# A change to a kernel

A Trainium2 kernel in raw Bass. Each change is traced through the code before it is run; then its result is given, and at the end why.

## The inputs

From the reference program:

~~~python
kernel_name = 'mk_gnn_ffn_d1_gnn_r32_e16d57'
~~~

The reference program's inputs, by name, type and shape:

~~~text
x: float32 [3125, 256]
src: int32 [53125]
dst: int32 [53125]
edge_attr_4: float32 [53125, 4]
L0_gnn_mlp_w: float32 [5, 512, 256]
L0_gnn_mlp_b: float32 [5, 256]
L0_gnn_ew1: float32 [5, 1, 128]
L0_gnn_ew2: float32 [5, 3, 128]
L0_gnn_bn_g: float32 [5, 256]
L0_gnn_bn_b: float32 [5, 256]
L0_ffn_Wg: float32 [256, 8]
L0_ffn_bg: float32 [8]
L0_ffn_bias: float32 [8]
L0_ffn_W1: float32 [8, 256, 512]
L0_ffn_b1: float32 [8, 512]
L0_ffn_W2: float32 [8, 512, 256]
L0_ffn_b2: float32 [8, 256]
~~~

## The kernel

This version passes the check below. Parts that the changes do not touch are left out, as marked.

~~~python
import concourse.bass as bass
from concourse import mybir
from contextlib import ExitStack
F32 = mybir.dt.float32
I32 = mybir.dt.int32
U32 = mybir.dt.uint32
I16 = mybir.dt.int16
U8 = mybir.dt.uint8
BF16 = mybir.dt.bfloat16
F16 = mybir.dt.float16
F8 = mybir.dt.float8e4
SIZE = {F32: 4, I32: 4, U32: 4, I16: 2, U8: 1, BF16: 2, F16: 2, F8: 1}
# ... lines 13 to 15 left out
N = 3125
D = 256
E = 53125
L = 5
P = 125
NT = N // P
H = D // 128
CH = 128
NCH = 416
NB = 4
CB = NCH // NB
U = 8
W = 50
NW = (N + W - 1) // W
LANES = NW + NT
# ... lines 31 to 33 left out
NCHP = NCH + U
DST_PAD = 3500
FIELDS = 5
GROUPS = (NT + FIELDS - 1) // FIELDS
assert GROUPS * FIELDS == NT
GW = GROUPS * W
# ... lines 40 to 45 stand in the diff
BIG = 1000.0
CQ = 500
COLS = [(q, min(CQ, N - q)) for q in range(0, N, CQ)]
NQ = len(COLS)
PARTS = 3
K4 = PARTS * PARTS * 4
LN_EPS = 1e-5
BN_EPS = 1e-5
# ... lines 54 to 59 stand in the diff
F = 512
FK = F // 128
TT = 128
J = (2 * N + NE * (TT - 1)) // TT
XB = 4
assert J % XB == 0
def gnn_ffn_program(nc, x, src, dst, edge_attr, mlp_w, mlp_b, ew1, ew2, bn_g, bn_b,
                    wg, bg, gbias, w1, b1, w2, b2, out):
    ctx = ExitStack()
    with ctx:
        base = (nc.sbuf_base + 31) // 32 * 32
        class Region:
            def __init__(self, start):
                self.at = start
            def __call__(self, name, shape, dt):
                n = SIZE[dt]
                for s in shape[1:]:
                    n *= s
                t = nc.alloc_sbuf_tensor_at(name, shape, dt, offset=base + self.at)
                self.at = (self.at + n + 31) // 32 * 32
                assert base + self.at <= nc.sbuf_usable_end, name
                return t
        def sem(name):
            return ctx.enter_context(nc.semaphore(name))
        bank = [ctx.enter_context(nc.psum_tensor(f"bank{i}", [128, 512], F32)) for i in range(8)]
        keep = Region(0)
        at = keep("at", [P, NT * N], F8)
        hT_at = keep.at
        hT = keep("hT", [128, H, N], F32)
        dinvB_at = keep.at
        dinvB = keep("dinvB", [128, N], F32)
        s4T = keep("s4T", [K4, N], BF16)
        keep.at = (dinvB_at + 2 * 4 * N + 31) // 32 * 32
        maskK = keep("maskK", [K4, PARTS], F32)
        ident = keep("ident", [128, 128], F32)
# ... lines 95 to 104 left out
        w_at = r.at
# ... lines 106 to 110 left out
        r.at = max(r.at, (w_at + NCHP * 12 * SIZE[BF16] + 31) // 32 * 32)
# ... lines 112 to 118 left out
        cfi = r("cfi", [128, 2, H], I32)
        inv = r("inv", [128, H], F32)
# ... lines 121 to 157 stand in the diff
        r = Region(w_at)
        cnt1 = r("cnt1", [128, 2, U // 2, GW, 2], BF16)
        ohS = r("ohS", [128, 2, U // 2, 128, 2], BF16)
        assert r.at <= w_end
# ... lines 162 to 171 left out
        powI = r("powI", [128, NCH], I32)
        cmm = r("cmm", [CB, 2, NB], F32)
        cmmB = r("cmmB", [CB, 2 * NB, LANES], F32)
# ... lines 175 to 189 left out
        xin = r("xin", [P, NT, D], F32)
        s4r_at = r.at
        s4r = r("s4r", [12, NW * W], F32)
        s16 = r("s16", [128, NCH], I16)
        iotaT2 = r("iotaT2", [128, NT, 2], I16)
        xrs = r("xrs", [P, NT], F32)
# ... lines 196 to 202 stand in the diff
        ohL = r("ohL", [128, 2, HB // 2, P, 2], BF16)
        ohG = r("ohG", [128, 2, HB // 2, NT, 2], BF16)
        dtile = r("dtile", [128, NCH], I16)
        dplace = r("dplace", [128, NCH], I16)
        iotaL = r("iotaL", [128, P, 2], I16)
        deg = r("deg", [NT, P], F32)
        deg1 = r("deg1", [NT, P], F32)
        dsd = r("dsd", [NT, P], F32)
        dt1 = r("dt1", [NT, P], F32)
        drem = r("drem", [P, 2, NT], F32)
# ... lines 213 to 218 stand in the diff
        s4K = r("s4K", [P, NT, K4], F32)
        s4s = r("s4s", [P, NT, 4], F32)
# ... lines 221 to 230 left out
        after = r.at
# ... lines 232 to 281 left out
        after = r.at
# ... lines 283 to 304 left out
        dinv_dram = nc.dram_tensor("dinv_dram", (N,), F32, kind="Internal").ap()
        m_dram = nc.dram_tensor("m_dram", (N, 2 * D), F16, kind="Internal").ap()
        sl_dram = nc.dram_tensor("sl_dram", (NCH * CH,), I16, kind="Internal").ap()
        s_mem = sem("s_mem")
        s_src = sem("s_src")
        s_dst = sem("s_dst")
        s_ea = sem("s_ea")
# ... lines 312 to 322 stand in the diff
        s_dv = sem("s_dv")
        s_po = sem("s_po")
        s_var = sem("s_var")
        s_std = sem("s_std")
        s_xn = sem("s_xn")
        s_xT = sem("s_xT")
        s_xTe = sem("s_xTe")
        s_hist = sem("s_hist")
# ... lines 331 to 356 stand in the diff
        s_s4r = sem("s_s4r")
        s_s4t = sem("s_s4t")
# ... lines 359 to 383 left out
        s_gr = [[sem(f"s_gr{l}_{j}") for j in range(U // 2)] for l in range(L)]
# ... lines 385 to 390 left out
        s_apart = sem("s_apart")
# ... lines 392 to 435 left out
        def tail_dmas(sp, tile, dram, width, s):
            full = (NB - 1) * CB * CH
            last = (CB - 1) * CH
            sp.dma_start(tile[:, 0:NB - 1, :], dram[0:full * width].rearrange("(b p e) -> p b e", b=NB - 1, p=CB)).then_inc(s, 16)
            sp.wait_ge(s_mem, 1)
            sp.dma_start(tile[0:CB - 1, NB - 1, :], dram[full * width:(full + last) * width].rearrange("(p e) -> p e", p=CB - 1)).then_inc(s, 16)
            rest = E - full - last
            sp.dma_start(tile[CB - 1:CB, NB - 1, 0:rest * width], dram[(full + last) * width:E * width].rearrange("(p e) -> p e", p=1)).then_inc(s, 16)
# ... lines 444 to 447 left out
        def chunk_of(first, i):
            return nc.s_assert_within(first + U * i, 0, NCH - 1, skip_runtime_bounds_check_because="a window's turns start before its last chunk")
        def first_chunk(eng, w):
            return eng.value_load(rng[0:1, bass.ds(w, 1)], min_val=0, max_val=MAX_FIRST)
        def turns(eng, w):
            return eng.value_load(rng[0:1, bass.ds(LANES + w, 1)], min_val=1, max_val=MAX_TURNS)
        def turns_before(eng, w, least=0):
            return eng.value_load(rng[0:1, bass.ds(2 * LANES + w, 1)], min_val=least, max_val=NW * MAX_TURNS)
# ... lines 456 to 468 left out
        def gather_pool(pool):
            pool.wait_ge(s_flag, 1)
            with pool.If(pool.value_load(flag[0:1, 0:1], min_val=0, max_val=1) == 1):
                total = all_turns(pool)
                for l in range(L):
# ... lines 474 to 478 left out
                    with pool.Fori(0, NT) as t:
                        first, mine, before = tile_turns(pool, t)
                        with pool.Fori(0, mine) as i:
                            n = pool.snap(l * total + before + i)
                            for j in range(U):
                                pool.wait_ge(s_gf, U * n + j + 1)
                                pool.tensor_copy(gix[:, j:j + 1], srcX[:, bass.ds(chunk_of(first, i) + j, 1)]).then_inc(s_ix, 1)
                                pool.wait_ge(s_ix, U * n + j + 1)
                                pool.sem_inc(s_apart, 1)
                                pool.indirect_dma_start(grow[:, j, :, :].rearrange("p k c -> p (k c)"), None, m_dram[:, :],
                                                        bass.IndirectOffsetOnAxis(ap=gix[:, j:j + 1], axis=0)).then_inc(s_gr[l][j // 2], 16)
                            for j in range(U // 2):
                                pool.wait_ge(s_gr[l][j], 32 * (before + i + 1))
                                pool.sem_inc(s_got, 2)
        def gather_dve(dve, l):
            total = all_turns(dve)
            if type(l) is int and l == 0:
                dve.sem_inc(s_gf, U)
                dve.sem_inc(s_ge, 1)
            dve.tensor_copy(iotaD[:, :], iotaD0[:, :]).then_inc(s_gi, 1)
            with dve.Fori(0, NT) as t:
                first, mine, before = tile_turns(dve, t)
                dve.wait_ge(s_gi, (NT + 1) * l + t + 1)
                dve.tensor_scalar(iotaD[:, :], iotaD[:, :], float(P), None, ALU.add).then_inc(s_gi, 1)
                dve.wait_ge(s_gi, (NT + 1) * l + t + 2)
                dve.sem_inc(s_apart, 1)
                with dve.Fori(0, mine) as i:
                    n = dve.snap(l * total + before + i)
                    c = chunk_of(first, i)
                    for j in range(U):
                        dve.wait_ge(s_gf, U * n + j + 1)
# ... lines 510 to 514 left out
        def gather_pe(pe, l):
            total = all_turns(pe)
            with pe.Fori(0, NT) as t:
                first, mine, before = tile_turns(pe, t)
# ... lines 519 to 534 left out
        def load_layer(sp, l):
            row = lambda a: a[bass.ds(l, 1), :]
# ... lines 537 to 548 left out
        def m_rows_act(act, base, normalise=None):
# ... lines 550 to 584 left out
            def step(ins):
                n[0] += 1
                ins.then_inc(s_ew, 1)
                dve.wait_ge(s_ew, base(EW_STEPS) + n[0])
# ... lines 589 to 660 left out
            def step(ins):
                count[0] += 1
                ins.then_inc(s_ls, 1)
                dve.wait_ge(s_ls, base(LAYER_STEPS) + count[0])
# ... lines 665 to 699 left out
        def normalise_act(act, prev, last_layer):
            def normalise(q):
# ... lines 702 to 704 left out
                for h in range(H):
                    last = act.activation(hT[:, h, a:a + w], hT[:, h, a:a + w], ACT.Identity if last_layer else ACT.Relu,
                                          bias=cf[:, 5, h:h + 1], scale=cf[:, 4, h:h + 1])
# ... lines 708 to 744 left out
        def experts_pool(pool, step):
# ... lines 746 to 755 left out
            def accumulate(j):
                before = pool.value_load(ts[0:1, j:j + 1], min_val=1, max_val=J + 1)
# ... lines 758 to 773 left out
        def experts_act(act):
# ... lines 775 to 799 left out
            def hidden(j, u):
                e = act.value_load(te[0:1, bass.ds(j, 1)], min_val=0, max_val=NE - 1)
                act.wait_ge(s_hT, j + 1)
                for k in range(FK):
                    last = act.activation(h1T[:, u, k, :], bank[4 + u][:, k * TT:(k + 1) * TT], ACT.Relu,
                                          bias=b1T[:, bass.ds(e, 1), k:k + 1].rearrange("p a b -> p (a b)"))
# ... lines 806 to 817 left out
        def experts_dve(dve, step, rounded, inverse_root):
# ... lines 819 to 882 left out
            dve.tensor_scalar(te[:, :], teF[:, :], float(NE - 1), None, ALU.min).then_inc(s_slot, 1)
# ... lines 884 to 886 left out
            for n in range(2):
                dve.tensor_tensor(idJ[:, n, :, 0, :], iotaJ[:, :].unsqueeze(1).to_broadcast([P, NT, J]),
                                  sltile[:, n, :].unsqueeze(2).to_broadcast([P, NT, J]), ALU.is_equal).then_inc(s_place, 1)
            for n in range(2):
                for k, (a, b) in enumerate(R_PIECES):
                    if n:
                        dve.wait_ge(s_idw, k + 1)
                    dve.tensor_tensor(ohR[:, a:b, :], iotaT[:, :].unsqueeze(1).to_broadcast([P, b - a, TT]),
                                      slplace[:, n, a:b].unsqueeze(2).to_broadcast([P, b - a, TT]), ALU.is_equal).then_inc(s_R, 1)
# ... lines 896 to 902 left out
            def result(j, u, k, free):
                e = dve.value_load(te[0:1, bass.ds(j, 1)], min_val=0, max_val=NE - 1)
                dve.wait_ge(s_y, j + 1)
                dve.tensor_tensor(ytt[:, u, :], bank[6 + u][:, 0:D], b2B[:, bass.ds(e, 1), :].rearrange("p a f -> p (a f)"), ALU.add).then_inc(s_yt, 1)
# ... lines 907 to 909 left out
                dve.tensor_scalar(ytb[:, k, :], ytt[:, u, :], wS[:, bass.ds(j, 1)], None, ALU.mult).then_inc(s_yb, 1)
# ... lines 911 to 923 left out
            before = J // XB - 2
            group(J // XB - 1, False, True)
        def experts_pe(pe):
# ... lines 927 to 989 left out
            def across(j, u):
                pe.wait_ge(s_h1c, j + 1)
                for k in range(FK):
                    last = pe.transpose(bank[4 + u][:, k * TT:(k + 1) * TT], h1[:, u, k * 128:(k + 1) * 128], ident[:, :])
                last.then_inc(s_hT, 1)
# ... lines 995 to 1023 left out
        def _(sp):
# ... lines 1025 to 1027 left out
            for lo, hi in SPANS:
                sp.dma_start(xin[lo:hi, :, :], node_rows(x, lo, hi)).then_inc(s_x, 16)
            sp.dma_start(wgs[:, :, :], wg.rearrange("(h p) e -> p h e", p=128)).then_inc(s_fw, 16)
            sp.dma_start(gbr[:, 0:1], bg.rearrange("(e a) -> e a", a=1)).then_inc(s_fw, 16)
            sp.dma_start(gbr[:, 1:2], gbias.rearrange("(e a) -> e a", a=1)).then_inc(s_fw, 16)
            sp.wait_ge(s_slC, 1)
            sp.dma_start(sl_dram.rearrange("(b p e) -> p b e", b=NB, p=CB), slC[:, :, :]).then_inc(s_sld, 16)
# ... lines 1035 to 1050 stand in the diff
            with sp.Fori(1, L) as l:
                sp.wait_ge(s_bn, l)
                load_layer(sp, l)
            experts_sp(sp)
        @block.gpsimd
        def _(pool):
            done = [0]
            def step(ins):
                done[0] += 1
                ins.then_inc(s_po, 1)
                pool.wait_ge(s_po, done[0])
            pool.memset(dstI[:, NB - 1, :], DST_PAD)
            pool.memset(srcI[:, NB - 1, :], 0)
            pool.memset(eaC[:, NB - 1, :], 0.0).then_inc(s_mem, 1)
            step(pool.memset(ident[:, :], 0.0))
            pool.affine_select(out=ident[:, :], in_=ident[:, :], compare_op=ALU.not_equal, fill=1.0, base=0,
                               pattern=[[-1, 128]], channel_multiplier=1)
            pool.memset(ones[:, :], 1.0).then_inc(s_mem, 1)
            pool.iota(cidx[:, :], pattern=[[1, NCH]], base=0, channel_multiplier=0, allow_small_or_imprecise_dtypes=True)
            pool.iota(lane[:, 0:1], pattern=[[0, 1]], base=0, channel_multiplier=1, allow_small_or_imprecise_dtypes=True)
            pool.iota(iotaP[:, :], pattern=[[0, 1]], base=0, channel_multiplier=1, allow_small_or_imprecise_dtypes=True)
            pool.iota(iotaL[:, :, :], pattern=[[1, P], [0, 2]], base=0, channel_multiplier=0)
# ... lines 1073 to 1082 stand in the diff
                               pattern=[[1, P]], channel_multiplier=-1)
            pool.iota(iota8[:, :], pattern=[[1, NE]], base=0, channel_multiplier=0, allow_small_or_imprecise_dtypes=True)
            pool.iota(iotaT[:, :], pattern=[[1, TT]], base=0, channel_multiplier=0, allow_small_or_imprecise_dtypes=True)
# ... lines 1086 to 1100 stand in the diff
        def _(dve):
            done = [0]
            def step(ins):
                done[0] += 1
                ins.then_inc(s_dv, 1)
                dve.wait_ge(s_dv, done[0])
# ... lines 1107 to 1116 left out
            dve.tensor_copy(dstC[:, :, :], dstI[:, :, :]).then_inc(s_edges, 1)
            dve.wait_ge(s_src, 48)
            dve.tensor_copy(srcC[:, :, :], srcI[:, :, :]).then_inc(s_edges, 1)
# ... lines 1120 to 1126 stand in the diff
            dve.scalar_tensor_tensor(slC[:, :, :].rearrange("p b e -> p (b e)"), tb[0:CB, :], float(-P), sc, ALU.mult, ALU.add).then_inc(s_slC, 1)
            dve.wait_ge(s_tp, 8)
            srcE = ta[:, 0:NCH]
            step(dve.memset(srcX[:, NCH:NCHP], 0))
            step(dve.tensor_copy(srcX[:, 0:NCH], bank[1][:, 0:NCH]))
# ... lines 1132 to 1139 stand in the diff
            step(dve.tensor_scalar(tg[:, :], dstE[:, 0:NCH], float(-(P // 2)), 1.0 / P, ALU.add, ALU.mult))
            rounded(srcE, tg[:, :], tg[:, :])
            step(dve.tensor_copy(dtile[:, :], srcE))
            step(dve.scalar_tensor_tensor(dplace[:, :], srcE, float(-P), dstE[:, 0:NCH], ALU.mult, ALU.add))
# ... lines 1144 to 1150 stand in the diff
            step(dve.scalar_tensor_tensor(key16[:, 0:NCH], tg[:, :], float(KEY), dstE[:, 0:NCH], ALU.mult, ALU.add))
# ... lines 1152 to 1158 stand in the diff
            rounded(rowK[:, 0:1], rowK[:, 0:1], rowK[:, 1:2])
            for a in range(PARTS):
                dve.tensor_scalar(maskK[:, a:a + 1], rowK[:, 0:1], float(a), None, ALU.is_equal)
# ... lines 1162 to 1169 left out
            dve.wait_ge(s_minmax, 2)
# ... lines 1171 to 1177 left out
            step(dve.tensor_scalar(lohi2[:, 0:1], lohi[:, 0:1], BIG, float(MAX_FIRST), ALU.add, ALU.min))
            step(dve.tensor_tensor(lohi[:, 1:2], lohi[:, 1:2], lohi2[:, 0:1], ALU.subtract))
# ... lines 1180 to 1186 stand in the diff
            for lanes in (slice(0, NW, 2), slice(1, NW, 2), slice(NW, LANES)):
                mine = rngf[:, 1, lanes]
                step(dve.tensor_tensor_scan(rngf[:, 2, lanes], ones[0:1, 0:mine.shape[1]], mine, 0.0, ALU.mult, ALU.add))
            step(dve.tensor_copy(rng[:, 3 * LANES:3 * LANES + 1], rngf[:, 2, LANES - 1:LANES]))
            dve.tensor_tensor(rng[:, 2 * LANES:3 * LANES], rngf[:, 2, :], rngf[:, 1, :], ALU.subtract).then_inc(s_rng, 1)
            def by_pairs(a, width):
                n = a.shape[1] // 2
                return a.rearrange("p (c k) -> p c k", k=2).unsqueeze(2).to_broadcast([128, n, width, 2])
            def to_all(a, n):
                return a.unsqueeze(1).to_broadcast([128, n, a.shape[1], 2])
            dve.wait_ge(s_rng, 1)
            for side in range(2):
# ... lines 1199 to 1205 stand in the diff
                    step(last)
                    for n in range(NT):
# ... lines 1208 to 1213 left out
                    dve.scalar_tensor_tensor(xsh[:, :], xmv[:, :, 0], -1.0, xrs[:, :], ALU.mult, ALU.mult).then_inc(s_xf, 1)
                if b >= 2:
                    dve.wait_ge(s_histf, b - 1)
                c = b * HB
                dve.tensor_tensor(ohG[:, b % 2, :, :, :], to_all(iotaT2[:, :, :], HB // 2), by_pairs(dtile[:, c:c + HB], NT), ALU.is_equal)
                dve.tensor_tensor(ohL[:, b % 2, :, :, :], to_all(iotaL[:, :, :], HB // 2), by_pairs(dplace[:, c:c + HB], P), ALU.is_equal).then_inc(s_hist, 1)
            dve.wait_ge(s_eaE, 4)
            dve.wait_ge(s_sld, 16)
            dve.tensor_tensor(ohM[:, :, :, :], to_all(iotaT2[:, :, :], NCH // 2), by_pairs(s16[:, :], NT), ALU.not_equal).then_inc(s_ohM, 1)
            dve.wait_ge(s_deg, 1)
            step(dve.tensor_copy(deg[:, :], bank[6][0:NT, 0:P]))
            step(dve.tensor_scalar(deg1[:, :], deg[:, :], 1.0, None, ALU.max))
            dve.sem_inc(s_var, 1)
# ... lines 1227 to 1233 stand in the diff
            step(dve.tensor_copy(dpart[:, 1, :], drem[:, 0, :]))
            step(dve.tensor_tensor(drem[:, 1, :], drem[:, 0, :], dpart[:, 1, :], ALU.subtract))
# ... lines 1236 to 1279 stand in the diff
                if u:
                    dve.wait_ge(s_at, u)
                dve.tensor_scalar(encB[:, 0, :], encI[:, u % 2, :], NIBBLES, None, ALU.bitwise_and)
                dve.tensor_scalar(encB[:, 1, :], encI[:, u % 2, :], 4, NIBBLES, ALU.logical_shift_right, ALU.bitwise_and).then_inc(s_nib, 1)
            def attribute_sums():
# ... lines 1285 to 1295 left out
                step(dve.tensor_tensor(s4P[:, :, :], s4s[:, :, :], s4h[:, 1, :, :], ALU.subtract))
                dve.tensor_copy(part[2], thrice(s4P[:, :, :])).then_inc(s_s4K, 1)
            dve.wait_ge(s_s4, NQ)
# ... lines 1299 to 1313 stand in the diff
                    nibbles(w // 2 - 1)
                if w == 5:
                    dve.wait_ge(s_dBd, 32)
# ... lines 1317 to 1326 left out
            dve.tensor_scalar(flag[:, :], bank[0][0:1, 0:1], float(E), None, ALU.not_equal).then_inc(s_flag, 1)
# ... lines 1328 to 1342 left out
        def _(act):
            for j in range(4):
                act.wait_ge(s_tp, 9 + j)
                act.activation(eaE[:, :, j], bank[2 + j][:, 0:NCH], ACT.Copy).then_inc(s_eaE, 1)
# ... lines 1347 to 1362 stand in the diff
                act.activation(s4r[:, a:a + width], bank[S4_BANKS[q % 2]][0:12, 0:width], ACT.Copy).then_inc(s_s4r, 1)
            for u in range(PAIRS + 1):
                if u < PAIRS:
# ... lines 1366 to 1368 left out
                    act.activation(encI[:, u % 2, :], bank[u % 2][0:P, 0:GROUPS * PW], ACT.Copy).then_inc(s_enc, 1)
# ... lines 1370 to 1383 left out
                if 4 <= u < 4 + NQ:
# ... lines 1385 to 1387 left out
                    act.activation(s4T[:, a:a + w], bank[S4_BANKS[q % 2]][0:K4, 0:w], ACT.Copy).then_inc(s_s4Te, 1)
# ... lines 1389 to 1401 left out
        def _(pe):
            pe.wait_ge(s_mem, 2)
            for n, tile in enumerate((dstC, srcC)):
# ... lines 1405 to 1411 stand in the diff
                last.then_inc(s_minmax, 1)
# ... lines 1413 to 1432 stand in the diff
                    pe.wait_ge(s_xTe, t - 1)
# ... lines 1434 to 1441 stand in the diff
            for b in range(NLB):
                pe.wait_ge(s_ohT, b + 1)
                if b >= 2:
                    pe.wait_ge(s_ds, b - 1)
                out_b = bank[b % 2][:, 0:LB * NT]
                pe.matmul(out_b.rearrange("p (a c t) -> p a c t", c=2, t=NT), negI[:, :], ohM[:, b * LB // 2:(b + 1) * LB // 2, :, :].rearrange("p a t c -> p a c t"),
                          start=True, stop=False)
                for c in range(LB):
# ... lines 1450 to 1462 stand in the diff
                    pe.matmul(bank[S4_BANKS[q % 2]][0:12, 0:CQ], zeros[:, 0:12], nought(CQ), start=True, stop=False)
# ... lines 1464 to 1472 stand in the diff
            pe.wait_ge(s_s4r, NQ)
            for t in range(NT):
                last = pe.transpose(bank[7][0:P, 12 * t:12 * (t + 1)], s4r[:, t * P:(t + 1) * P], ident[0:12, 0:12])
            last.then_inc(s_s4t, 1)
            pe.sem_inc(s_tr, NT)
# ... lines 1478 to 1489 left out
            for w in range(NW):
                side, u = w % 2, w // 2
                out_w = bank[u % 2][:, 0:GROUPS * PW].rearrange("p (g n) -> p g n", g=GROUPS)[:, :, W * side:W * (side + 1)]
                mine, before = turns(pe, w), turns_before(pe, w)
# ... lines 1494 to 1497 left out
                with pe.Fori(0, mine) as i:
                    pe.wait_ge(s_oh[side], before + i + 1)
                    pe.sem_inc(s_apart, 1)
# ... lines 1501 to 1503 left out
                    last.then_inc(s_free[side], 1)
                if side or w == NW - 1:
                    pe.matmul(bank[u % 2][:, 0:GROUPS * PW], zeros[:, 0:128], nought(GROUPS * PW), start=False, stop=True).then_inc(s_cnt, 1)
# ... lines 1507 to 1549 left out
~~~

## The check

Each version is built for the chip and then run in the instruction-level simulator with its race detector on. The run must end, and the outputs must be finite and agree with the reference within bounds. A version can fail by a data race, a semaphore race, a deadlock, NaN or inf, wrong values, a read of memory that it has not written, or a refusal by the build. The simulator fills memory that was never written with NaN and refuses most reads of bytes that still belong to an earlier tile.

## Change 1, to the kernel above

~~~diff
--- before.py
+++ after.py
@@ -40,6 +40,8 @@
 PW = 2 * W
 HB = 26
 NHB = NCH // HB
+X_AT = 4
+ACROSS_AT = 7
 NIBBLES = 0x0F0F0F
 KEY = 3584
 MAGIC = 12582912.0
@@ -54,6 +56,8 @@
 H0_EXP = 11
 LB = 16
 NLB = NCH // LB
+SLOTS = 5
+SLAB = NCH // 2
 DENSE = H * NQ * NT
 DENSE_W = 6
 NE = 8
@@ -121,37 +125,36 @@
         m_at = r.at
         m = r("m", [P, NT, 2, D], F16)
         dst3 = r("dst3", [128, NCHP], I16)
-        sl16 = r("sl16", [128, NCHP], I16)
         key16 = r("key16", [128, NCHP], I16)
-        pow16 = r("pow16", [128, NCHP], BF16)
+        slpow = r("slpow", [128, 2, NCHP], BF16)
+        nowK = r("nowK", [128, 2, U], I16)
+        nowT = r("nowT", [128, 2, 2, U], BF16)
+        nowD = r("nowD", [128, 2, U], I16)
+        nowW = r("nowW", [128, 2, U, 12], BF16)
         iotaP = r("iotaP", [128, 1], F32)
         zeros = r("zeros", [128, 128], BF16)
         rng = r("rng", [1, 3 * LANES + 1], I32)
         negI = r("negI", [128, 128], BF16)
         iotaD0 = r("iotaD0", [128, P + 1], I16)
         iotaD = r("iotaD", [128, P + 1], I16)
-        iotaS = r("iotaS", [128, 128, 2], I16)
+        iotaS = r("iotaS", [128, 128, 2], BF16)
         sums = r("sums", [P, PAIRS * FIELDS], F32)
         bad = r("bad", [P, 1], F32)
         encB = r("encB", [P, 2, GROUPS * PW], I32)
         r = Region((dinvB_at + 4 * N + 31) // 32 * 32 + (2 * N + 31) // 32 * 32)
+        encI_at = r.at
         encI = r("encI", [P, 2, GROUPS * PW], I32)
-        iotaK = r("iotaK", [128, 2, GW, 2], I16)
+        iotaK = r("iotaK", [128, GW, 2], I16)
         assert r.at <= dinvB_at + 2 * 4 * N
         r = Region(xstart)
         eaE = r("eaE", [128, NCH, 4], F32)
         dsrc = r("dsrc", [128, NCH], F32)
-        slrow_at = r.at
-        slrow = r("slrow", [128, 2, LB * CH], I16)
-        ohT_at = r.at
+        slrow = [r(f"slrow{i}", [128, LB * CH], I16) for i in range(2)]
         ohT = r("ohT", [P, 2, LB * CH], BF16)
         assert r.at <= w_at
-        r = Region(slrow_at)
-        v4 = r("v4", [128, NCH, 4], F32)
-        assert r.at <= ohT_at
-        r = Region(ohT_at)
-        v4b = r("v4b", [128, NCH, 4], F32)
-        assert r.at <= w_at
+        r = Region(encI_at)
+        rem = r("rem", [128, SLAB, 4], F32)
+        assert r.at <= dinvB_at + 2 * 4 * N
         r = Region(w_at)
         w12 = r("w12", [128, NCHP, 12], BF16)
         assert r.at <= w_end
@@ -196,7 +199,7 @@
         xsh = r("xsh", [P, NT], F32)
         dinvT = r("dinvT", [NT, P], F32)
         dpart = r("dpart", [P, 3, NT], BF16)
-        iotaD2 = r("iotaD2", [128, 2, W, 2], I16)
+        iotaD2 = r("iotaD2", [128, W, 2], I16)
         ohD = r("ohD", [128, 2, U // 2, W, 2], BF16)
         assert r.at <= hT_at
         r = Region(hT_at)
@@ -213,6 +216,7 @@
         assert r.at <= dinvB_at
         r = Region(0)
         ohM = r("ohM", [128, NCH // 2, NT, 2], BF16)
+        slrow += [r(f"slrow{i}", [128, LB * CH], I16) for i in range(2, SLOTS)]
         assert r.at <= s4r_at - 4 * NT * D
         s4K_at = NT * 4 * CQ + 16
         r = Region(s4K_at)
@@ -312,11 +316,9 @@
         s_x = sem("s_x")
         s_edges = sem("s_edges")
         s_eaE = sem("s_eaE")
-        s_cmm = sem("s_cmm")
         s_tp = sem("s_tp")
         s_minmax = sem("s_minmax")
         s_lohi = sem("s_lohi")
-        s_rngp = sem("s_rngp")
         s_rng = sem("s_rng")
         s_slC = sem("s_slC")
         s_sld = sem("s_sld")
@@ -331,26 +333,23 @@
         s_histf = sem("s_histf")
         s_deg = sem("s_deg")
         s_dT = sem("s_dT")
-        s_dPT = sem("s_dPT")
-        s_eq = [sem(f"s_eq{r}") for r in range(2)]
+        s_now = [sem(f"s_now{r}") for r in range(2)]
         s_oh = [sem(f"s_oh{r}") for r in range(2)]
         s_free = [sem(f"s_free{r}") for r in range(2)]
         s_cnt = sem("s_cnt")
         s_enc = sem("s_enc")
-        s_iotaK = sem("s_iotaK")
         s_nib = sem("s_nib")
         s_xf = sem("s_xf")
         s_at = sem("s_at")
         s_dBd = sem("s_dBd")
         s_dpart = sem("s_dpart")
-        s_slr = [sem(f"s_slr{i}") for i in range(2)]
+        s_slr = [sem(f"s_slr{i}") for i in range(SLOTS)]
         s_ohT = sem("s_ohT")
         s_ohM = sem("s_ohM")
         s_negI = sem("s_negI")
         s_lk = sem("s_lk")
         s_ds = sem("s_ds")
-        s_w12 = sem("s_w12")
-        s_iotaD2 = sem("s_iotaD2")
+        s_nowD = [sem(f"s_nowD{r}") for r in range(2)]
         s_ohD = [sem(f"s_ohD{r}") for r in range(2)]
         s_freeD = [sem(f"s_freeD{r}") for r in range(2)]
         s_s4 = sem("s_s4")
@@ -1035,16 +1034,21 @@
             sp.wait_ge(s_sld, 16)
             row = sl_dram.rearrange("(b e) -> b e", b=NLB)
             def places(b):
-                sp.dma_start(slrow[:, b % 2, :], row[b:b + 1, :].to_broadcast([128, LB * CH])).then_inc(s_slr[b % 2], 16)
+                sp.dma_start(slrow[b % SLOTS][:, :], row[b:b + 1, :].to_broadcast([128, LB * CH])).then_inc(s_slr[b % SLOTS], 16)
             places(0)
             places(1)
+            sp.wait_ge(s_rng, 1)
+            sp.wait_ge(s_xf, 1)
+            for b in range(2, SLOTS):
+                places(b)
             sp.wait_ge(s_dT, 1)
             sp.dma_start(dinv_dram.rearrange("(t p) -> t p", p=P), dinvT[:, :]).then_inc(s_dBd, 16)
-            sp.wait_ge(s_dBd, 16)
-            sp.dma_start(dinvB[:, :], dinv_dram.rearrange("(a n) -> a n", a=1).to_broadcast([128, N])).then_inc(s_dBd, 16)
-            for b in range(2, NLB):
-                sp.wait_ge(s_ohT, b - 1)
+            for b in range(SLOTS, NLB):
+                sp.wait_ge(s_ohT, b - SLOTS + 1)
                 places(b)
+                if b == NLB - SLOTS:
+                    sp.wait_ge(s_dBd, 16)
+                    sp.dma_start(dinvB[:, :], dinv_dram.rearrange("(a n) -> a n", a=1).to_broadcast([128, N])).then_inc(s_dBd, 16)
             sp.wait_ge(s_cnt, PAIRS)
             sp.wait_ge(s_ez, 1)
             load_layer(sp, 0)
@@ -1073,10 +1077,9 @@
             pool.iota(iotaT2[:, :, :], pattern=[[1, NT], [0, 2]], base=0, channel_multiplier=0)
             pool.memset(zeros[:, :], 0.0)
             pool.iota(iotaD0[:, :], pattern=[[1, P + 1]], base=-P, channel_multiplier=0)
-            pool.iota(iotaS[:, :, :], pattern=[[1, 128], [0, 2]], base=0, channel_multiplier=0).then_inc(s_mem, 1)
-            for w in range(2):
-                pool.iota(iotaD2[:, w, :, :], pattern=[[1, W], [0, 2]], base=W * w, channel_multiplier=0).then_inc(s_iotaD2, 1)
-                pool.iota(iotaK[:, w, :, :], pattern=[[KEY, GROUPS], [1, W], [0, 2]], base=W * w, channel_multiplier=0).then_inc(s_iotaK, 1)
+            pool.iota(iotaD2[:, :, :], pattern=[[1, W], [0, 2]], base=0, channel_multiplier=0)
+            pool.iota(iotaK[:, :, :], pattern=[[KEY, GROUPS], [1, W], [0, 2]], base=0, channel_multiplier=0)
+            pool.iota(iotaS[:, :, :], pattern=[[1, 128], [0, 2]], base=0, channel_multiplier=0, allow_small_or_imprecise_dtypes=True).then_inc(s_mem, 1)
             pool.memset(zt[:, :], 0.0).then_inc(s_cst, 1)
             step(pool.memset(tri[:, :], 1.0))
             pool.affine_select(out=tri[:, :], in_=tri[:, :], compare_op=ALU.is_gt, fill=0.0, base=0,
@@ -1086,15 +1089,6 @@
             pool.iota(iotaN[:, :], pattern=[[P, NT]], base=1, channel_multiplier=1, allow_small_or_imprecise_dtypes=True)
             pool.iota(iotaX[:, :], pattern=[[0, 1]], base=N + 1, channel_multiplier=1, allow_small_or_imprecise_dtypes=True)
             pool.iota(iotaJ[:, :], pattern=[[1, J]], base=0, channel_multiplier=0, allow_small_or_imprecise_dtypes=True).then_inc(s_cst, 1)
-            pool.wait_ge(s_rng, 1)
-            for w in range(2, NW):
-                pool.wait_ge(s_ohD[w % 2], turns_before(pool, w, 1))
-                pool.sem_inc(s_apart, 1)
-                pool.iota(iotaD2[:, w % 2, :, :], pattern=[[1, W], [0, 2]], base=W * w, channel_multiplier=0).then_inc(s_iotaD2, 1)
-            for w in range(2, NW):
-                pool.wait_ge(s_oh[w % 2], turns_before(pool, w, 1))
-                pool.sem_inc(s_apart, 1)
-                pool.iota(iotaK[:, w % 2, :, :], pattern=[[KEY, GROUPS], [1, W], [0, 2]], base=W * w, channel_multiplier=0).then_inc(s_iotaK, 1)
             gather_pool(pool)
             experts_pool(pool, step)
         @block.vector
@@ -1120,7 +1114,7 @@
             dve.wait_ge(s_edges, 2)
             dve.tensor_reduce(cmm[:, 0, :], dstC[:, :, :], axis=XYZ, op=ALU.min)
             step(dve.tensor_reduce(cmm[:, 1, :], dstC[:, :, :], axis=XYZ, op=ALU.max))
-            dve.tensor_copy(cmmB[:, :, :], cmm[:, :, :].rearrange("p a b -> p (a b)").unsqueeze(2).to_broadcast([CB, 2 * NB, LANES])).then_inc(s_cmm, 1)
+            dve.tensor_copy(cmmB[:, :, :], cmm[:, :, :].rearrange("p a b -> p (a b)").unsqueeze(2).to_broadcast([CB, 2 * NB, LANES])).then_inc(s_edges, 1)
             sc = srcC[:, :, :].rearrange("p b e -> p (b e)")
             step(dve.tensor_scalar(ta[0:CB, :], sc, float(-(P // 2)), 1.0 / P, ALU.add, ALU.mult))
             rounded(tb[0:CB, :], ta[0:CB, :], ta[0:CB, :])
@@ -1132,8 +1126,7 @@
             tileE = tb[:, 0:NCH]
             step(dve.memset(dstE[:, NCH:NCHP], float(DST_PAD)))
             step(dve.memset(key16[:, NCH:NCHP], DST_PAD))
-            step(dve.memset(pow16[:, NCH:NCHP], 0.0))
-            step(dve.memset(sl16[:, NCH:NCHP], 0))
+            step(dve.memset(slpow[:, :, NCH:NCHP], 0.0))
             step(dve.memset(dst3[:, NCH:NCHP], DST_PAD))
             step(dve.tensor_copy(dst3[:, 0:NCH], bank[0][:, 0:NCH]))
             step(dve.tensor_copy(dstE[:, 0:NCH], bank[0][:, 0:NCH]))
@@ -1144,7 +1137,7 @@
             step(dve.tensor_copy(srcE, bank[1][:, 0:NCH]))
             step(dve.tensor_scalar(tg[:, :], srcE, float(-(P // 2)), 1.0 / P, ALU.add, ALU.mult))
             rounded(tileE, tg[:, :], tg[:, :])
-            step(dve.scalar_tensor_tensor(sl16[:, 0:NCH], tileE, float(-P), srcE, ALU.mult, ALU.add))
+            step(dve.scalar_tensor_tensor(slpow[:, 0, 0:NCH], tileE, float(-P), srcE, ALU.mult, ALU.add))
             step(dve.tensor_copy(s16[:, :], tileE))
             step(dve.tensor_scalar(srcE, tileE, -(FIELDS - 1) / 2, 1.0 / FIELDS, ALU.add, ALU.mult))
             rounded(tg[:, :], srcE, srcE)
@@ -1152,7 +1145,7 @@
             step(dve.scalar_tensor_tensor(srcE, tg[:, :], float(-FIELDS), tileE, ALU.mult, ALU.add))
             step(dve.tensor_scalar(srcE, srcE, 4.0, 127.0, ALU.mult, ALU.add))
             step(dve.tensor_scalar(powI[:, :], srcE, float(2 ** 23), None, ALU.mult))
-            step(dve.tensor_copy(pow16[:, 0:NCH], powI[:, :].bitcast(F32)))
+            step(dve.tensor_copy(slpow[:, 1, 0:NCH], powI[:, :].bitcast(F32)))
             dve.tensor_scalar(negI[:, :], ident[:, :], -4.0, None, ALU.mult).then_inc(s_negI, 1)
             dve.wait_ge(s_mem, 3)
             step(dve.tensor_scalar(rowK[:, 0:1], iotaP[0:K4, :], -(K4 // PARTS - 1) / 2, PARTS / K4, ALU.add, ALU.mult))
@@ -1180,7 +1173,7 @@
             step(dve.tensor_scalar(lohi[:, 1:2], lohi[:, 1:2], 1.0 / U, (U - 1) / (2 * U), ALU.mult, ALU.add))
             rounded(lohi2[:, 1:2], lohi[:, 1:2], lohi[:, 1:2])
             dve.tensor_scalar(lohi2[:, 1:2], lohi2[:, 1:2], 1.0, None, ALU.max).then_inc(s_lohi, 1)
-            dve.wait_ge(s_rngp, 1)
+            dve.wait_ge(s_minmax, 3)
             row = rngf[:, :, :].rearrange("p a t -> p (a t)")
             step(dve.tensor_copy(row[:, 0:2 * LANES], bank[0][0:1, 0:2 * LANES]))
             step(dve.tensor_copy(rng[:, 0:2 * LANES], row[:, 0:2 * LANES]))
@@ -1199,7 +1192,7 @@
                 dve.sem_inc(s_free[side], 1)
                 dve.sem_inc(s_freeD[side], 1)
             for b in range(NHB):
-                if b == NHB // 2:
+                if b == X_AT:
                     dve.wait_ge(s_x, 32)
                     for n in range(NT):
                         last = dve.bn_stats(xst[:, n, :], xin[:, n, :])
@@ -1227,7 +1220,7 @@
             dve.wait_ge(s_std, 2)
             inverse_root(dinvT[:, :], deg1[:, :], dsd[:, :], dt1[:, :])
             dve.scalar_tensor_tensor(dinvT[:, :], deg[:, :], 1.0, dinvT[:, :], ALU.min, ALU.mult).then_inc(s_dT, 1)
-            dve.wait_ge(s_dPT, 1)
+            dve.wait_ge(s_dT, 2)
             step(dve.tensor_copy(dinvP[:, :], bank[7][0:P, 0:NT]))
             step(dve.tensor_copy(dpart[:, 0, :], dinvP[:, :]))
             step(dve.tensor_tensor(drem[:, 0, :], dinvP[:, :], dpart[:, 0, :], ALU.subtract))
@@ -1236,44 +1229,58 @@
             step(dve.tensor_copy(dpart[:, 2, :], drem[:, 1, :]))
             dve.sem_inc(s_dpart, 1)
             def sources(b):
-                dve.wait_ge(s_slr[b % 2], 16 * (b // 2 + 1))
+                dve.wait_ge(s_slr[b % SLOTS], 16 * (b // SLOTS + 1))
                 if b >= 2:
                     dve.wait_ge(s_lk, b - 1)
-                dve.tensor_scalar(ohT[:, b % 2, :], slrow[0:P, b % 2, :], iotaP[0:P, :], None, ALU.is_equal).then_inc(s_ohT, 1)
+                dve.tensor_scalar(ohT[:, b % 2, :], slrow[b % SLOTS][0:P, :], iotaP[0:P, :], None, ALU.is_equal).then_inc(s_ohT, 1)
             def low_half(t):
                 dve.wait_ge(s_hi, t + 1)
                 dve.scalar_tensor_tensor(m[:, t, 1, :], xin[:, t, :], dinvP[:, t:t + 1], m[:, t, 0, :], ALU.mult, ALU.subtract).then_inc(s_lo, 1)
+            def parts(k, lo):
+                chunks = slice(lo, lo + SLAB)
+                if k == 0:
+                    step(dve.tensor_tensor(eaE[:, chunks, :], eaE[:, chunks, :], dsrc[:, chunks].unsqueeze(2).to_broadcast([128, SLAB, 4]), ALU.mult))
+                if k == 1:
+                    step(dve.tensor_copy(w12[:, chunks, 0:4], eaE[:, chunks, :]))
+                if k == 2:
+                    step(dve.tensor_tensor(rem[:, :, :], eaE[:, chunks, :], w12[:, chunks, 0:4], ALU.subtract))
+                if k == 3:
+                    step(dve.tensor_copy(w12[:, chunks, 4:8], rem[:, :, :]))
+                if k == 4:
+                    step(dve.tensor_tensor(eaE[:, chunks, :], rem[:, :, :], w12[:, chunks, 4:8], ALU.subtract))
+                if k == 5:
+                    step(dve.tensor_copy(w12[:, chunks, 8:12], eaE[:, chunks, :]))
+            step(dve.memset(w12[:, NCH:NCHP, :], 0.0))
             sources(0)
             for b in range(NLB):
                 if b + 1 < NLB:
                     sources(b + 1)
-                if b:
-                    low_half(b - 1)
                 dve.wait_ge(s_lk, b + 1)
                 dve.tensor_reduce(dsrc[:, b * LB:(b + 1) * LB], bank[b % 2][:, 0:LB * NT].rearrange("p (c s) -> p c s", s=NT), axis=XYZ, op=ALU.max).then_inc(s_ds, 1)
-            for t in range(NLB - 1, NT):
-                low_half(t)
+                if b == SLAB // LB:
+                    dve.wait_ge(s_ds, SLAB // LB)
+                parts(b - SLAB // LB, 0)
             dve.wait_ge(s_ds, NLB)
-            dve.wait_ge(s_lk, NLB)
-            step(dve.tensor_tensor(v4[:, :, :], eaE[:, :, :], dsrc[:, :].unsqueeze(2).to_broadcast([128, NCH, 4]), ALU.mult))
-            step(dve.memset(w12[:, NCH:NCHP, :], 0.0))
-            step(dve.tensor_copy(w12[:, 0:NCH, 0:4], v4[:, :, :]))
-            step(dve.tensor_tensor(v4b[:, :, :], v4[:, :, :], w12[:, 0:NCH, 0:4], ALU.subtract))
-            step(dve.tensor_copy(w12[:, 0:NCH, 4:8], v4b[:, :, :]))
-            step(dve.tensor_tensor(v4[:, :, :], v4b[:, :, :], w12[:, 0:NCH, 4:8], ALU.subtract))
-            dve.tensor_copy(w12[:, 0:NCH, 8:12], v4[:, :, :]).then_inc(s_w12, 1)
+            for k in range(6):
+                parts(k, SLAB)
             dve.memset(ewT[:, :, :], 0.0)
             dve.memset(inv[:, :], 2.0 ** -H0_EXP).then_inc(s_ez, 1)
-            dve.wait_ge(s_w12, 1)
             dve.wait_ge(s_ez, 1)
+            ahead = first_chunk(dve, 0), turns(dve, 0), turns_before(dve, 0)
             for w in range(NW):
                 side = w % 2
-                first, mine, before = first_chunk(dve, w), turns(dve, w), turns_before(dve, w)
-                dve.wait_ge(s_iotaD2, w + 1)
+                first, mine, before = ahead
                 with dve.Fori(0, mine) as i:
+                    c = chunk_of(first, i)
                     dve.wait_ge(s_freeD[side], before + i + 1)
-                    dve.tensor_tensor(ohD[:, side, :, :, :], to_all(iotaD2[:, side, :, :], U // 2),
-                                      by_pairs(dst3[:, bass.ds(chunk_of(first, i), U)], W), ALU.is_equal).then_inc(s_ohD[side], 1)
+                    dve.tensor_scalar(nowD[:, side, :], dst3[:, bass.ds(c, U)], float(-W * w), None, ALU.add)
+                    dve.tensor_copy(nowW[:, side, :, :], w12[:, bass.ds(c, U), :]).then_inc(s_nowD[side], 1)
+                    dve.wait_ge(s_nowD[side], before + i + 1)
+                    dve.tensor_tensor(ohD[:, side, :, :, :], to_all(iotaD2[:, :, :], U // 2),
+                                      by_pairs(nowD[:, side, :], W), ALU.is_equal).then_inc(s_ohD[side], 1)
+                ahead = first_chunk(dve, (w + 1) % NW), turns(dve, (w + 1) % NW), turns_before(dve, (w + 1) % NW)
+                if w % 2 == 0 and w // 2 < NT:
+                    low_half(w // 2)
             zero = lambda n: 0
             def nibbles(u):
                 dve.wait_ge(s_enc, u + 1)
@@ -1299,15 +1306,19 @@
             evicted = 0
             for w in range(NW):
                 side = w % 2
-                first, mine, before = first_chunk(dve, w), turns(dve, w), turns_before(dve, w)
-                dve.wait_ge(s_iotaK, w + 1)
+                first, mine, before = ahead
                 with dve.Fori(0, mine) as i:
                     c = chunk_of(first, i)
                     dve.wait_ge(s_free[side], before + i + 1)
-                    dve.tensor_tensor(ohS[:, side, :, :, :], to_all(iotaS[:, :, :], U // 2), by_pairs(sl16[:, bass.ds(c, U)], 128), ALU.is_equal).then_inc(s_eq[side], 1)
-                    dve.tensor_tensor(cnt1[:, side, :, :, :], to_all(iotaK[:, side, :, :], U // 2), by_pairs(key16[:, bass.ds(c, U)], GW), ALU.is_equal)
-                    dve.wait_ge(s_eq[side], before + i + 1)
-                    dve.tensor_tensor(ohS[:, side, :, :, :], ohS[:, side, :, :, :], by_pairs(pow16[:, bass.ds(c, U)], 128), ALU.mult).then_inc(s_oh[side], 1)
+                    dve.tensor_copy(nowT[:, side, :, :], slpow[:, :, bass.ds(c, U)])
+                    dve.tensor_scalar(nowK[:, side, :], key16[:, bass.ds(c, U)], float(-W * w), None, ALU.add).then_inc(s_now[side], 1)
+                    dve.wait_ge(s_now[side], (before + i) * 2 + 1)
+                    dve.tensor_tensor(ohS[:, side, :, :, :], to_all(iotaS[:, :, :], U // 2), by_pairs(nowT[:, side, 0, :], 128), ALU.is_equal).then_inc(s_now[side], 1)
+                    dve.tensor_tensor(cnt1[:, side, :, :, :], to_all(iotaK[:, :, :], U // 2), by_pairs(nowK[:, side, :], GW), ALU.is_equal)
+                    dve.wait_ge(s_now[side], (before + i) * 2 + 2)
+                    dve.tensor_tensor(ohS[:, side, :, :, :], ohS[:, side, :, :, :], by_pairs(nowT[:, side, 1, :], 128), ALU.mult).then_inc(s_oh[side], 1)
+                if w + 1 < NW:
+                    ahead = first_chunk(dve, w + 1), turns(dve, w + 1), turns_before(dve, w + 1)
                 if w == 1:
                     attribute_sums()
                 if side and w > 1:
@@ -1347,16 +1358,24 @@
             act.wait_ge(s_var, 1)
             act.activation(xsd[:, :], xve[:, :], ACT.Sqrt).then_inc(s_std, 1)
             act.wait_ge(s_xf, 1)
+            def normal(t):
+                act.activation(xin[:, t, :], xin[:, t, :], ACT.Identity, scale=xrs[:, t:t + 1], bias=xsh[:, t:t + 1]).then_inc(s_xn, 1)
+            def turned(t):
+                act.wait_ge(s_xT, t + 1)
+                act.activation(hT[:, :, t * P:(t + 1) * P], bank[4 + t % 2][:, 0:H * P].rearrange("p (h n) -> p h n", h=H), ACT.Copy).then_inc(s_xTe, 1)
+            early = (NHB - ACROSS_AT) * 2
             for t in range(NT):
-                act.activation(xin[:, t, :], xin[:, t, :], ACT.Identity, scale=xrs[:, t:t + 1], bias=xsh[:, t:t + 1]).then_inc(s_xn, 1)
+                normal(t)
+                if 1 <= t <= early:
+                    turned(t - 1)
             act.wait_ge(s_var, 2)
             act.activation(dsd[:, :], deg1[:, :], ACT.Sqrt).then_inc(s_std, 1)
             act.wait_ge(s_dpart, 1)
             act.wait_ge(s_xn, NT)
             for t in range(NT):
                 act.activation(m[:, t, 0, :], xin[:, t, :], ACT.Copy, scale=dinvP[:, t:t + 1]).then_inc(s_hi, 1)
-                act.wait_ge(s_xT, t + 1)
-                act.activation(hT[:, :, t * P:(t + 1) * P], bank[4 + t % 2][:, 0:H * P].rearrange("p (h n) -> p h n", h=H), ACT.Copy).then_inc(s_xTe, 1)
+                if early + t < NT:
+                    turned(early + t)
             for q, (a, w) in enumerate(COLS):
                 act.wait_ge(s_s4, q + 1)
                 width = min(CQ, NW * W - a)
@@ -1405,7 +1424,7 @@
                 pe.wait_ge(s_edges, n + 1)
                 for b in range(NB):
                     pe.transpose(bank[n][:, b * CB:(b + 1) * CB], tile[:, b, :], ident[0:CB, 0:CB]).then_inc(s_tp, 1)
-            pe.wait_ge(s_cmm, 1)
+            pe.wait_ge(s_edges, 3)
             for n in range(2):
                 for b in range(NB):
                     last = pe.matmul(bank[6 + n][0:LANES, b * CB:(b + 1) * CB], cmmB[:, n * NB + b, :], ident[0:CB, 0:CB], start=True, stop=True)
@@ -1413,20 +1432,13 @@
             pe.wait_ge(s_lohi, 1)
             for n in range(2):
                 last = pe.matmul(bank[0][0:1, n * LANES:(n + 1) * LANES], lohi2[:, n:n + 1], ident[0:LANES, 0:LANES], start=True, stop=True)
-            last.then_inc(s_rngp, 1)
+            last.then_inc(s_minmax, 1)
             pe.wait_ge(s_ea, 48)
             for j in range(4):
                 for b in range(NB):
                     last = pe.transpose(bank[2 + j][:, b * CB:(b + 1) * CB], eaC[:, b, j:j + 4 * (CH - 1) + 1:4], ident[0:CB, 0:CB])
                 last.then_inc(s_tp, 1)
             pe.wait_ge(s_rng, 1)
-            for b in range(NHB):
-                pe.wait_ge(s_hist, b + 1)
-                for j in range(HB):
-                    last = pe.matmul(bank[6][0:NT, 0:P], ohG[:, b % 2, j // 2, :, j % 2], ohL[:, b % 2, j // 2, :, j % 2],
-                                     start=b == 0 and j == 0, stop=b == NHB - 1 and j == HB - 1)
-                last.then_inc(s_histf if b < NHB - 1 else s_deg, 1)
-            pe.wait_ge(s_eaE, 4)
             def across(t):
                 pe.wait_ge(s_xn, t + 1)
                 if t >= 2:
@@ -1434,8 +1446,19 @@
                 for h in range(H):
                     last = pe.transpose(bank[4 + t % 2][:, h * P:(h + 1) * P], xin[:, t, h * 128:(h + 1) * 128], ident[0:P, 0:P])
                 last.then_inc(s_xT, 1)
+            for b in range(NHB):
+                pe.wait_ge(s_hist, b + 1)
+                for j in range(HB):
+                    last = pe.matmul(bank[6][0:NT, 0:P], ohG[:, b % 2, j // 2, :, j % 2], ohL[:, b % 2, j // 2, :, j % 2],
+                                     start=b == 0 and j == 0, stop=b == NHB - 1 and j == HB - 1)
+                last.then_inc(s_histf if b < NHB - 1 else s_deg, 1)
+                if b == ACROSS_AT:
+                    pe.wait_ge(s_eaE, 4)
+                if b >= ACROSS_AT:
+                    for t in range(2 * (b - ACROSS_AT), 2 * (b - ACROSS_AT) + 2):
+                        across(t)
             pe.wait_ge(s_dT, 1)
-            pe.transpose(bank[7][0:P, 0:NT], dinvT[:, :], ident[0:NT, 0:NT]).then_inc(s_dPT, 1)
+            pe.transpose(bank[7][0:P, 0:NT], dinvT[:, :], ident[0:NT, 0:NT]).then_inc(s_dT, 1)
             pe.wait_ge(s_dpart, 1)
             pe.wait_ge(s_ohM, 1)
             pe.wait_ge(s_negI, 1)
@@ -1450,13 +1473,12 @@
                     for k in range(3):
                         last = pe.matmul(out_b[:, c * NT:(c + 1) * NT], ohT[:, b % 2, c * CH:(c + 1) * CH], dpart[:, k, :], start=False, stop=c == LB - 1 and k == 2)
                 last.then_inc(s_lk, 1)
-                if b < NT:
-                    across(b)
-            pe.wait_ge(s_w12, 1)
+                if b + 2 * (NHB - ACROSS_AT) < NT:
+                    across(b + 2 * (NHB - ACROSS_AT))
             for w in range(NW):
                 side, q = w % 2, W * w // CQ
                 out_w = bank[S4_BANKS[q % 2]][0:12, W * w - CQ * q:W * (w + 1) - CQ * q]
-                first, mine, before = first_chunk(pe, w), turns(pe, w), turns_before(pe, w)
+                mine, before = turns(pe, w), turns_before(pe, w)
                 if W * w == CQ * q:
                     if q >= 2:
                         pe.wait_ge(s_s4r, q - 1)
@@ -1464,9 +1486,8 @@
                 with pe.Fori(0, mine) as i:
                     pe.wait_ge(s_ohD[side], before + i + 1)
                     pe.sem_inc(s_apart, 1)
-                    c = chunk_of(first, i)
                     for j in range(U):
-                        last = pe.matmul(out_w, w12[:, bass.ds(c + j, 1), :].rearrange("p a k -> p (a k)"), ohD[:, side, j // 2, :, j % 2], start=False, stop=False)
+                        last = pe.matmul(out_w, nowW[:, side, j, :], ohD[:, side, j // 2, :, j % 2], start=False, stop=False)
                     last.then_inc(s_freeD[side], 1)
                 if w == NW - 1 or W * (w + 1) == CQ * (q + 1):
                     pe.matmul(bank[S4_BANKS[q % 2]][0:12, 0:CQ], zeros[:, 0:12], nought(CQ), start=False, stop=True).then_inc(s_s4, 1)
~~~

### Trace

1. The diff in its order.
   - Constants X_AT=4, ACROSS_AT=7, SLOTS=5, SLAB=208.
   - `sl16` and `pow16` become `slpow`; new `nowK/nowT/nowD/nowW`; `iotaS` becomes BF16; `iotaK` and `iotaD2` lose their window axis.
   - `rem` goes at `encI_at`, replacing `v4`/`v4b`; `slrow` becomes five tiles, two at the old place and three after `ohM` in `Region(0)`.
   - Semaphores s_cmm, s_rngp, s_dPT, s_w12, s_iotaK, s_iotaD2 and s_eq go; s_now and s_nowD come; s_edges, s_minmax and s_dT take extra increments.
   - SP: five-slot row loads; the dinvB load moves to b==21.
   - Pool: iotas are written once, and the per-window loops go.
   - DVE: statistics at b==4; w12 is built in two slabs by `parts`; windows subtract W*w; low_half moves into the first window loop.
   - ACT: `turned(t)` is interleaved with `normal(t)`.
   - PE: `across` moves into the histogram loop; the matmul reads `nowW`.

2. Merged semaphores. s_edges: DVE increments for dstC, srcC, cmmB, and PE waits for 1, 2, 3. s_minmax: the wait for 2 closes before s_lohi, and PE increments to 3 only after s_lohi, so DVE's wait for 3 has one meaning. s_dT: DVE gives 1, then PE, having waited for 1, gives 2. Each is one ordered chain.

3. `rem` is 208*4*4 = 3328 bytes. `encI` is 2*5*100*4 = 4000 bytes, so `rem` ends before `iotaK`, which Pool wrote early. ACT writes encI only after the counting matmuls, which need s_oh, which DVE raises after the last stepped `parts`. No overlap in time.

4. Row slots. Tiles 2 to 4 start after ohM (20800 bytes) and end at 33088, guarded by an assert. SP waits for s_rng and s_xf before filling them. Later places(b) waits for s_ohT >= b-4; for b=5 that is 1, so ohT of block 0 has read slot 0. DVE waits for 16*(b//5+1): b=5 asks 32 on slot 0. At b=21 the dinvB load is issued after s_dBd reaches 16; DVE asks for 32 at w==5. These counts meet.

5. `parts`: at b=13 DVE waits for s_ds >= 13, covering dsrc columns 0..207; k=0..5 runs at b=13..18. The second slab waits for s_ds >= 26. Each part is a `step`, so reads follow writes. `w12` is memset before sources(0); the earlier tenants of w_at are on left-out lines.

6. Windows. s_nowD is waited for at before+i+1 with one increment per trip; s_now at 2(before+i)+1 and +2 with two per trip. The first trip asks 1 and 2. `nowW` of a side is rewritten only after s_freeD of that side, which PE raises after its last matmul. In the first loop, the unincremented nowD write precedes the counted nowW write on the same in-order queue. The Trainium skill's page on the Vector engine warns that program order there does not make a read-after-write safe; here the reader waits on the second instruction, which comes after the first and before the wait.

7. ACT and PE trip counts. NHB = 416/26 = 16, early = 9*2 = 18. PE runs across(0..17) at b=7..15, then across(18..24) at source blocks 0..6. ACT runs turned(0..17) after normal(1..18), then turned(18..24). across(2) waits for s_xTe 1, which ACT gives after normal(1). s_xf comes from DVE at b=4, before PE's b=7. No cycle. Banks 4 and 5 are freed by the wait for s_eaE 4 at b==7; the histogram keeps bank 6.

8. Is the destination of `turned` free that early? It writes `hT[:, :, t * P:(t + 1) * P]`. `hT_at = keep.at` stands just before `hT = keep("hT", [128, H, N], F32)`, so hT occupies 25000 bytes from hT_at. The layout hunk ends with `r = Region(hT_at)`, and the next printed line is `ohL = r("ohL", [128, 2, HB // 2, P, 2], BF16)`, followed by ohG, dtile, dplace, iotaL, deg and others up to `assert r.at <= dinvB_at`. So ohL starts at the same byte as hT: half 0 takes 2*13*125*2 = 6500 bytes, 0..6499, half 1 takes 6500..12999; ohG takes 2600 bytes after that.

9. turned(0) by bytes: h=0 writes 0..499, h=1 writes 12500..12999. It waits only for s_xT >= 1, from PE's across(0) after the block-7 matmuls. DVE writes ohL half b%2: block 8 writes half 0 after `dve.wait_ge(s_histf, 7)`, meaning block 6 has been read. Block 8's write and PE's reads of it therefore have no order with ACT's write of bytes 0..499. Block 9 likewise writes half 1 while bytes 12500..12999 are being written.

10. Does another line order them? In the old code ACT called these copies after `act.wait_ge(s_dpart, 1)`, which follows s_deg and the whole histogram. In the new code the eighteen early copies stand before `act.wait_ge(s_var, 2)` and that wait. ACT's earlier waits are s_tp, s_var 1 and s_xf, and s_xf is given at b=4. turned(1) writes 500..999 and 13000..13499, the latter in ohG. None of these waits covers blocks 8 to 15. The suspicion stands.

11. Consequences: block 8's one-hot tiles would also be overwritten by float data on some schedules, so degrees could be wrong. The unordered access comes first, and it exists on every schedule since PE must run blocks 8 to 15 after across(0).

12. Weighing: steps 2 to 7 leave no failure. Steps 8 to 10 give ACT writing hT over ohL and ohG while DVE fills them and PE reads them, with no semaphore between. The race detector is expected to report this before any value is compared.

Verdict before the run: it fails with a data race (chance of passing: 3 in 100).

### Result

The version failed with a data race.

~~~text
RaceCondition: Single-core race (core 0)
WRITE(hT_50) without proper synchronization with prior op WRITE(ohL_140) which is DVE instruction #146, but this WRITE is only synchronized with DVE instructions through #144.
Prior Instruction I-2911 : DVE TensorTensor out=[dt.bfloat16@ohL_140_set:[[6500, 128], [1, 3250]]] in=[dt.int16@iotaL_144_set:[[250, 128], [0, 13], [1, 250]], dt.int16@dplace_143_set+208:[[416, 128], [2, 13], [0, 125], [1, 2]]] op=AluOpType.is_equal  update:S[s_hist]++1
Current Instruction I-12738 : ACT Activation wait:S[s_xT]>=1 out=[dt.float32@hT_50_set:[[6250, 128], [3125, 2], [1, 125]]] in=[dt.float32@bank4_set:[[512, 128], [1, 250]], 0, 1, 0] func=ActivationFunctionType.Copy  update:S[s_xTe]++1
~~~

## Trying a fix

Steps 8 to 10 found this fault. DVE #146 is the `s_hist` write at `dplace` offset 208, block 8, into `ohL` half 0; ACT's `turned(0)` waits only `s_xT` >= 1, reaching #144. The first transpose must follow block 15's matmuls; `ACROSS_AT` supplies both loops.

~~~diff
--- before.py
+++ after.py
@@ -42,5 +42,5 @@
 NHB = NCH // HB
 X_AT = 4
-ACROSS_AT = 7
+ACROSS_AT = 15
 NIBBLES = 0x0F0F0F
 KEY = 3584
~~~

`across(0)` now follows PE's wait for `s_hist` 16 and all histogram reads, so `s_xT` 1 covers both. Only tiles 0 and 1 are early; they write bytes 0..999 and 12500..13499, below `dtile`, `deg` and `drem`. Tiles 2 to 24 come after `s_dpart`, at source blocks 0 to 22. `early` becomes 2, and neither early transpose needs `s_xTe`. The remaining risk is another fault in the rewritten windows or in left-out tenants that this race hid. Chance of passing: 82 in 100.

The patched version passed the check.

The run confirms the order; a chip was not tried. Strictly, it is ACT's copy into `hT` that must follow block 15's matmuls; the transposes write only PSUM, and this patch delays both. This cures the fault, but gives up much overlap: two transposes, not eighteen, stay in the histogram loop, and ACT's `normal(2)` onward wait behind `turned(0)`, hence behind block 15. Another place, untested, is to issue up to ten after block 15: `turned(9)` ends at byte 17499, below `deg` at 17824.

## Why change 1 failed

The deciding rule comes from the code and the message: two engines' accesses to the same bytes, at least one of them a write, need a semaphore path between them, and it must cover the last conflicting access. Before the change, every copy into `hT` stood after `act.wait_ge(s_dpart, 1)`, behind the whole histogram. The Trainium skill's architecture page calls unsynced concurrent access a real hazard, so a chip can get wrong one-hots or a wrong `hT`; not run.

The trace in hindsight. Steps 8 to 10 decided it, and the run of the patched version bears them out.

The 6500-byte half, the 2600 bytes of `ohG`, 12500 as the start of h=1, early = 18 in the failing version and the slot end at 33088 all recount correctly. Tiles start at multiples of 32 bytes, so `ohG` starts at byte 13024: of the bytes 13000..13499 in step 10, the first 24 are padding and the rest lie in `ohG`.

Step 3 rests partly on left-out lines, since ACT's wait before writing `encI` is not printed. Step 5 says that earlier tenants of `w_at` are left out.

The patched version keeps the merged semaphores, the five slots, `rem` and the window copies. Its pass settles those doubts for the simulator only. No second fault showed; the overlap with `ohG` in step 10 belongs to the same fault and is ordered by the same patch.

Step 7's trip counts change with the patch: PE runs `across(0)` and `across(1)` at b=15, then `across(2)` to `across(24)` at source blocks 0 to 22, and ACT's `early` is 2.

To carry over. When a change moves a write ahead of a wait, list every tile placed at the same bytes as its destination, and check that, for each whose uses are meant to come before the write, the waits still ahead of it cover the last write and read of the shared bytes.
